# A change to a kernel

A Trainium2 kernel in raw Bass. Each change is traced through the code before it is run; then its result is given, and at the end why.

## The inputs

From the reference program:

~~~python
kernel_name = 'mk_flamingo_gated_d1_seqx_r2_1c6727'
~~~

The reference program's inputs, by name, type and shape:

~~~text
x: float32 [4, 1024, 512]
ctx_1024: float32 [4, 64, 512]
g_xattn: float32 [1]
g_ffn: float32 [1]
L0_xattn_w_q: float32 [512, 1024]
L0_xattn_w_k: float32 [512, 1024]
L0_xattn_w_v: float32 [512, 1024]
L0_xattn_w_o: float32 [1024, 512]
L0_ffn_w_gate: float32 [1536, 512]
L0_ffn_w_up: float32 [1536, 512]
L0_ffn_w_down: float32 [512, 1536]
~~~

## The kernel

This version passes the check below. Parts that the changes do not touch are left out, as marked.

~~~python
from contextlib import ExitStack
import concourse.bass as bass
from concourse import mybir
F32 = mybir.dt.float32
F32R = mybir.dt.float32r
I16 = mybir.dt.int16
U16 = mybir.dt.uint16
ALU = mybir.AluOpType
ACT = mybir.ActivationFunctionType
X = mybir.AxisListType.X
RMAX = bass.bass_isa.ReduceOp.max
P = 128
B, S, H = 4, 1024, 512
CK = 64
HEADS, HD = 16, 64
INNER = HEADS * HD
I = 1536
TOK = B * S
KT = H // P
PAIRS = HEADS // 2
IT = I // P
QT = TOK // P
BQ = S // P
# ... lines 24 to 32 left out
def at(sem, base, n):
    assert n + LEAD[sem.name] >= 1, (sem.name, n)
    return sem, base + (n + LEAD[sem.name])
# ... lines 36 to 39 left out
def flamingo_block(nc, x, ctx, g_xattn, g_ffn, w_q, w_k, w_v, w_o, w_gate, w_up, w_down, out):
    xf = x.rearrange("b s d -> (b s) d")
    cf = ctx.rearrange("b s d -> (b s) d")
    of = out.rearrange("b s d -> (b s) d")
    wsc = [[nc.dram_tensor(f"w{n}_{part}", (P, IT * 512), F32).ap() for part in ("hi", "lo")]
           for n in ("gate", "up", "down")]
    x1_d = nc.dram_tensor("x1_d", (TOK, H), F32).ap()
    xn_d = nc.dram_tensor("xn_d", (TOK, H), F32).ap()
# ... lines 48 to 50 left out
    w_src = [w_gate.rearrange("(r c p) k -> r c p k", r=ROUNDS, p=P),
             w_up.rearrange("(r c p) k -> r c p k", r=ROUNDS, p=P),
             w_down.rearrange("(r p) (c k) -> r c p k", p=P, c=3)]
    with ExitStack() as top:
        phase_sems = []
        def sb(scope, name, shape, dt):
            return scope.enter_context(nc.sbuf_tensor(name, shape, dt))
        def pb(scope, name, n=512):
            return scope.enter_context(nc.psum_tensor(name, [P, n], F32))
        def sem(name, lead=0):
            s = nc.alloc_semaphore(name=name)
            LEAD[s.name] = lead
            phase_sems.append(s)
            return s
# ... lines 65 to 72 left out
        mk = (nc, sb, pb, sem, phase_sems)
        ident = sb(top, "ident", [P, P], F32)
        mask = sb(top, "mask", [P, CK], F32)
# ... lines 76 to 81 left out
        sci = sb(top, "sci", [P, 2], I16)
        scu = sb(top, "scu", [P, 2], U16)
        (TG_X, TG_F, RAW_X, RAW_F, S_X, INV_X, S_G, INV_G, S_U, INV_U, C_F, S_F2, S_O, C_O, C_OUT,
         T0, T1, T2, T3, T4, AMAX, GPOS, GNEG, AP2, AN2) = [sc[:, n:n + 1] for n in range(25)]
        w_in = [[lasting(f"w_{n}_in{c}") for c in range(4)] for n in ("gate", "up", "down")]
        xr_in = [lasting(f"g_xr_in{n}") for n in range(2)]
# ... lines 88 to 96 stand in the diff
                wv = sb(early, "wv", [P, KT, INNER], F32)
            with ExitStack() as early:
                Ah = sb(early, "Ah", [P, KT, INNER], F32R)
                Al = sb(early, "Al", [P, KT, INNER], F32R)
            x_pair = [[sb(ff, f"xp{part}{n}", [P, KT, 512], F32R) for part in ("h", "l")] for n in range(2)]
# ... lines 102 to 114 stand in the diff
                gate_phase(mk, xn_d, xr, xr_in, pX, x_d, x_pair, gate_d, wsc, w_src, W, w_in[0], load_w, ident, S_X, INV_X, GPOS, GNEG)
            first_u = [sem(f"x_u_in{n}") for n in range(2)]
            nq = sb(ff, "nq", [P, QT, I], I16)
            up_phase(mk, x_d, x_pair, first_u, gate_d, up_d, W, w_in[1], load_w, ident, nq, umx, fmx, sci, scu, S_X,
                     (GPOS, GNEG, sc[:, 23:25], AMAX, S_G, INV_G, S_F2, C_F, S_U, INV_U), (T0, T1, T2, T3, T4))
            down_phase(mk, x_pair, first_u, up_d, x1_d, of, W, w_in[2], load_w[2], ident, nq, pmx,
                       (S_F2, S_U, INV_U, S_O, C_O, C_OUT, TG_F), (T0, T1, T2, T3))
ROUNDS = 4
def four_tiles(xn_d, T):
    return xn_d[bass.ds(T * 512, 512), :].rearrange("(q p) d -> p q d", p=P)
def turn_rows(pe, banks, rows, ident, kt):
    for q in range(4):
        mm = pe.transpose(banks[kt][:, q * P:(q + 1) * P], rows[:, q, kt * P:(kt + 1) * P], ident[:, :])
    return mm
def load_weights(eng, W, d, w_in, c):
    for part, src in zip(W, d):
# ... lines 131 to 150 stand in the diff
        self.deq_done, self.turned, self.lo_done = sem(f"{tag}_deq", NJ), sem(f"{tag}_turned", NJ), sem(f"{tag}_lo", NJ)
def blocks(ap):
    return ap.rearrange("p (b k) -> p b k", k=BLK)
def spread(ap):
    return ap.unsqueeze(2).to_broadcast([P, NBLK, BLK])
def job_load(sp, J, i, q, src):
    sp.wait_ge(*at(J.deq_done, J.R * i, q - J.NJ + 1))
    sp.sem_inc(J.apart, 1)
    sp.dma_start(J.w[q % J.NJ][:, :], src).then_inc(J.loaded[q % J.NJ], 16)
def job_scale(dve, J, i, q):
    n = q % J.NJ
    dve.wait_ge(*at(J.loaded[n], 16 * (J.R // J.NJ) * i, 16 * (q // J.NJ + 1)))
    dve.tensor_reduce(J.mx[:, n, :], blocks(J.w[n][:, :]), X, ALU.max, apply_absolute_value=True).then_inc(J.max_done, 1)
    dve.wait_ge(*at(J.max_done, J.R * i, q + 1))
    dve.tensor_scalar(J.s[:, n, :], J.mx[:, n, :], 1.0 / 7.0, TINY, ALU.mult, ALU.max).then_inc(J.scale_done, 1)
    dve.wait_ge(*at(J.scale_done, J.R * i, q + 1))
    dve.reciprocal(J.inv[:, n, :], J.s[:, n, :]).then_inc(J.inv_done, 1)
def job_divide(pool, J, i, q):
    n = q % J.NJ
    pool.wait_ge(*at(J.inv_done, J.R * i, q + 1))
    pool.tensor_tensor(blocks(J.w[n][:, :]), blocks(J.w[n][:, :]), spread(J.inv[:, n, :]), ALU.mult).then_inc(J.div_done, 1)
# ... lines 172 to 181 stand in the diff
    pe.wait_ge(*at(J.deq_done, J.R * i, q + 1))
    for kt in range(4):
# ... lines 184 to 200 stand in the diff
        if len(dst.shape) == 3:
            src = src.rearrange("p (i h) -> p i h", h=P)
        sp.dma_start(dst, src).then_inc(J.stored[n], 16)
def by_input(w, r, c):
    return [d[:, bass.ds(r * (3 * 512) + c * 512, 512)] for d in w]
def diagonal(act, t, bd, b, done):
    for a in range(2):
        rows = slice(a * 64, a * 64 + 64)
        act.activation(bd[rows, :, a * 64:a * 64 + 64], t[rows, :, bass.ds(CK * b, CK)], ACT.Copy).then_inc(done, 1)
def front_phase(mk, xf, cf, weights, shared, g_xattn, g_ffn, w_src, w_dst, load_gate, xr, xr_in, pS, pG, x1_d, xn_d, ident, mask, half,
# ... lines 211 to 219 stand in the diff
        xl = [sb(ph, f"xl{n}", [P, H], F32R) for n in range(2)]
        pr = [sb(ph, f"pr{n}", [P, INNER], F32) for n in range(2)]
        pTh = sb(ph, "pTh", [P, INNER], F32R)
        pTl = sb(ph, "pTl", [P, INNER], F32R)
        x1 = [sb(ph, f"x1{n}", [P, H], F32) for n in range(2)]
        x2 = [sb(ph, f"x2{n}", [P, H], F32) for n in range(2)]
# ... lines 226 to 231 left out
        smx = sb(ph, "smx", [P, 2, HEADS], F32)
        ssum = sb(ph, "ssum", [P, 2, HEADS], F32)
        srec = sb(ph, "srec", [P, 2, HEADS], F32)
        pT = pb(ph, "pT", 1024)
# ... lines 236 to 242 stand in the diff
            cT = sb(early, "cT", [P, KT, B * CK], F32)
        Vh = sb(ph, "Vh", [P, PAIRS, H], F32R)
        Vl = sb(ph, "Vl", [P, PAIRS, H], F32R)
        pw = [pS[0][:, 0:512], pS[0][:, 512:1024]]
        pk, pv = pS[1][:, 0:512], pS[1][:, 512:1024]
        ctx_in, wo_in, g_in = (sem(n) for n in ("ctx_in", "wo_in", "g_in"))
        wq_in, wk_in, wv_in = ([sem(f"{n}_in{r}") for r in range(2)] for n in ("wq", "wk", "wv"))
        x_in = [sem(f"x_in{n}") for n in range(BQ)]
        const_set, id_set, ctxT_ps, ctxT_sb, wqT_ps, wqT_sb, k_ps, k_sb, v_ps, v_sb, tanh_done, bd_zero = (sem(n) for n in
            ("const_set", "id_set", "ctxT_ps", "ctxT_sb", "wqT_ps", "wqT_sb", "k_ps", "k_sb", "v_ps", "v_sb", "tanh_done", "bd_zero"))
        (stats_done, mean_done, eps_done, rstd_done, xn_done, xT_ps, xh_done, xl_done,
         s_ps, max_done, sub_done, exp_done, sum_done, rec_done, prob_done,
         o_ps, x1_done, stats2_done, mean2_done, eps2_done, rstd2_done, x2_done, x2max_done) = (sem(n, 8) for n in
# ... lines 256 to 262 stand in the diff
        x1_out = [sem(f"x1_out{n}", 16) for n in range(2)]
        x2_out = [sem(f"x2_out{n}", 16) for n in range(2)]
        block = ph.enter_context(nc.Block())
        NCH = 16
        HC = INNER // 2
        def schedule(eng, step):
            for k in range(-2, 3):
                step(0, k, lambda j: j >= 0, False)
            with eng.Fori(0, B - 1) as b:
                for k in range(3, BQ + 3):
                    step(b, k, lambda j: True, True)
            for k in range(3, BQ + 3):
                step(B - 1, k, lambda j: j < BQ, False)
        def matrices(k, have):
            if k in (0, 1):
                return k, 0
            if k in (BQ, BQ + 1) and have(k):
                return k - BQ, 1
            return None, 0
        def job_at(k, jobs, delay):
            q = k - 3 - delay
            return q if jobs and 0 <= q < JB else None
        def job_src(b, q):
            q, b = q % JB, b + q // JB
            return w_src[q][bass.ds(b % 3, 1), :, :].rearrange("a p k -> (a p) k")
        def job_dst(b, q):
            return [d[:, bass.ds(q * (3 * 512) + b * 512, 512)] for d in w_dst]
        halves = [slice(h * 512, h * 512 + 512) for h in range(2)]
        def part(s, b, j, h):
            return at(s, 2 * BQ * b, 2 * j + h + 1)
        def tile(s, b, j):
            return at(s, BQ * b, j + 1)
        @block.sync
        def _(sp):
# ... lines 297 to 299 left out
            def load_x(j):
                sp.dma_start(xin[j][:, :], xf[j * P:(j + 1) * P, :]).then_inc(x_in[j], 16)
            sp.dma_start(cx[:, :, :], cf.rearrange("(t p) d -> p t d", p=P)).then_inc(ctx_in, 16)
            load(wk, w_k, wk_in, 0)
            load(wq, w_q, wq_in, 0)
            load(wk, w_k, wk_in, 1)
            load(wq, w_q, wq_in, 1)
            for j in range(2):
                load_x(j)
            for r in range(2):
                load(wv, w_v, wv_in, r)
            load_x(2)
            sp.dma_start(wo[:, :, :], w_o.rearrange("(t p) n -> p t n", p=P)).then_inc(wo_in, 16)
            for j in range(3, BQ):
                load_x(j)
            for q in range(2):
                job_load(sp, J, 0, q, w_src[q, 0, :, :])
            def step(b, k, have, jobs):
                j = k - 3
                if have(j):
                    n = j % 2
                    sp.wait_ge(*tile(x1_done, b, j))
                    sp.dma_start(x1_d[bass.ds(S * b + j * P, P), :], x1[n][:, :]).then_inc(x1_out[n], 16)
                    if have(j + BQ):
                        sp.dma_start(xin[j % BQ][:, :], xf[bass.ds(S * b + (j + BQ) * P, P), :]).then_inc(x_in[j % BQ], 16)
                    sp.wait_ge(*tile(x2_done, b, j))
                    sp.dma_start(xn_d[bass.ds(S * b + j * P, P), :], x2[n][:, :]).then_inc(x2_out[n], 16)
# ... lines 327 to 334 stand in the diff
                    if 7 <= k < 9:
                        sp.dma_start(xr[k - 7][:, :, :], four_tiles(xn_d, k - 7)).then_inc(xr_in[k - 7], 16)
                q = job_at(k, jobs, 2)
                if q is not None:
                    job_store(sp, J, b, q, job_dst(b, q))
                q = job_at(k, jobs, 1)
                if q is not None:
                    job_load(sp, J, b, q + J.NJ, job_src(b, q + J.NJ))
            schedule(sp, step)
# ... lines 344 to 350 stand in the diff
            pool.memset(ident[:, :], 0.0).then_inc(const_set, 1)
            pool.memset(mask[:, :], 0.0).then_inc(const_set, 1)
            pool.memset(half[:, 0:1], -0.5).then_inc(const_set, 1)
            pool.memset(half[:, 1:2], LN_EPS).then_inc(const_set, 1)
            pool.wait_ge(const_set, 4)
            pool.affine_select(out=ident[:, :], in_=ident[:, :], compare_op=ALU.not_equal, fill=1.0,
                               base=0, pattern=[[-1, P]], channel_multiplier=1).then_inc(id_set, 1)
            pool.affine_select(out=mask[:, :], in_=mask[:, :], compare_op=ALU.is_ge, fill=-10000.0,
# ... lines 359 to 365 stand in the diff
                pool.wait_ge(*tile(used, b, j - 2))
                pool.tensor_tensor(rs_[:, n, 0:1], mv_[:, n, 1:2], half[:, 1:2], ALU.add).then_inc(eps_s, 1)
                pool.wait_ge(*at(eps_s, 2 * BQ * b, 2 * j + 1))
                pool.tensor_tensor(rs_[:, n, 1:2], rs_[:, n, 0:1], half[:, 0:1], ALU.pow).then_inc(eps_s, 1)
                pool.wait_ge(*at(eps_s, 2 * BQ * b, 2 * j + 2))
                pool.sem_inc(apart_p, 1)
                pool.tensor_scalar(rs_[:, n, 2:3], mv_[:, n, 0:1], rs_[:, n, 1:2], -1.0, ALU.mult, ALU.mult).then_inc(rstd_s, 1)
            def step(b, k, have, jobs):
                if have(k - 3):
                    rstd(b, k - 3, mv2, rs2, mean2_done, eps2_done, rstd2_done, x2_done)
                if have(k + 2):
                    rstd(b, k + 2, mv, rs, mean_done, eps_done, rstd_done, xn_done)
                if have(k - 1):
                    j = k - 1
                    pool.wait_ge(*tile(rec_done, b, j))
                    p3 = pr[j % 2][:, :].rearrange("p (h c) -> p h c", c=CK)
                    pool.tensor_tensor(p3, p3, srec[:, j % 2, :].unsqueeze(2).to_broadcast([P, HEADS, CK]),
                                       ALU.mult).then_inc(prob_done, 1)
                q = job_at(k, jobs, 0)
                if q is not None:
# ... lines 386 to 388 left out
        def _(act):
            act.dma_start(RAW_X, g_xattn.unsqueeze(0).to_broadcast([P, 1])).then_inc(g_in, 16)
            act.dma_start(RAW_F, g_ffn.unsqueeze(0).to_broadcast([P, 1])).then_inc(g_in, 16)
            def normal(b, j, to, src, mv_, rs_, done):
                n = j % 2
                act.activation(to[n][:, :], src[:, :], ACT.Identity, bias=rs_[:, n, 2:3], scale=rs_[:, n, 1:2]).then_inc(done, 1)
            def step(b, k, have, jobs):
# ... lines 396 to 402 stand in the diff
                    for h, cs in enumerate(halves):
                        act.wait_ge(*part(pT_ps, b, j, h))
                        act.activation(pTh[:, cs], pT[:, cs], ACT.Copy).then_inc(pTh_done, 1)
                q = job_at(k, jobs, 2)
                if q is not None:
                    job_hi(act, J, b, q)
                def exponentials():
                    if have(k - 1):
                        j = k - 1
                        act.wait_ge(*tile(sub_done, b, j))
                        act.activation(pr[j % 2][:, :], pr[j % 2][:, :], ACT.Exp).then_inc(exp_done, 1)
                def high():
                    if have(k + 1):
# ... lines 416 to 418 left out
                        act.activation(xh[j % 2][:, :], pX[:, :], ACT.Copy).then_inc(xh_done, 1)
                def normals():
                    if have(k - 3):
                        j = k - 3
                        act.wait_ge(*tile(rstd2_done, b, j))
                        act.wait_ge(*at(x2_out[j % 2], 8 * BQ * b, 16 * (j // 2)))
                        act.wait_ge(*tile(x2max_done, b, j - 2))
                        normal(b, j, x2, x1[j % 2], mv2, rs2, x2_done)
                    if have(k + 2) and k + 2 >= 2:
# ... lines 428 to 430 left out
                        normal(b, j, xn, xin[j % BQ], mv, rs, xn_done)
# ... lines 432 to 434 left out
                for n in range(8) if which is not None else ():
                    if which == 0 and n == 2:
                        exponentials()
                    act.wait_ge(*at(ch_ps, NCH * b, NCH * ahead + 8 * which + n + 1))
                    if which == 0:
                        act.activation(Ah[:, n // 2, (n % 2) * 512:(n % 2 + 1) * 512], pT[:, (n % 2) * 512:(n % 2 + 1) * 512],
                                       ACT.Copy, scale=SCALE).then_inc(ch_hi, 1)
                    else:
                        act.activation(Vh[:, n, :], pT[:, (n % 2) * 512:(n % 2 + 1) * 512], ACT.Copy).then_inc(ch_hi, 1)
# ... lines 444 to 446 left out
            def copied(dst, src, ready, count, done):
                act.wait_ge(ready, count)
                act.activation(dst.rearrange("p a b -> p (a b)"), src, ACT.Copy).then_inc(done, 1)
# ... lines 450 to 453 left out
            act.activation(TG_F, RAW_F, ACT.Tanh).then_inc(tanh_done, 1)
            for r in range(ROUNDS):
                copied(kT[:, 2 * r:2 * r + 2, :], (pk, pv)[r % 2], k_ps, r + 1, k_sb)
# ... lines 457 to 462 stand in the diff
                copied(vT[:, 2 * r:2 * r + 2, :], (pk, pv)[r % 2], v_ps, r + 1, v_sb)
                if r == 1:
                    for j in range(2):
# ... lines 466 to 472 stand in the diff
            def chunk_low(b, ahead, which, n):
                dve.wait_ge(*at(ch_hi, NCH * b, NCH * ahead + 8 * which + n + 1))
                bank = pT[:, (n % 2) * 512:(n % 2 + 1) * 512]
                if which == 0:
                    cs = slice((n % 2) * 512, (n % 2 + 1) * 512)
                    dve.scalar_tensor_tensor(out=Al[:, n // 2, cs], in0=bank, scalar=SCALE, in1=Ah[:, n // 2, cs].bitcast(F32),
# ... lines 479 to 484 stand in the diff
                p3 = pr[n][:, :].rearrange("p (h c) -> p h c", c=CK)
                dve.wait_ge(*tile(s_ps, b, j))
                dve.wait_ge(*part(pT_ps, b, j - 2, 1))
                src = s3
                if j % BQ == 0:
                    dve.tensor_tensor(p3, s3, mask[:, :].unsqueeze(1).to_broadcast([P, HEADS, CK]), ALU.add).then_inc(masked, 1)
                    dve.wait_ge(masked, b + (j // BQ + 1))
# ... lines 492 to 494 left out
                dve.tensor_tensor(p3, src, smx[:, n, :].unsqueeze(2).to_broadcast([P, HEADS, CK]), ALU.subtract).then_inc(sub_done, 1)
            def statistics(b, j):
                n = j % 2
                dve.wait_ge(*at(x_in[j % BQ], 16 * b, 16 * (j // BQ + 1)))
                dve.wait_ge(*tile(mean_done, b, j - 2))
                dve.bn_stats(st[:, n, :], xin[j % BQ][:, :]).then_inc(stats_done, 1)
# ... lines 501 to 504 left out
            def residual(b, j):
                n = j % 2
                dve.wait_ge(*tile(o_ps, b, j))
                dve.wait_ge(*at(x1_out[n], 8 * BQ * b, 16 * (j // 2)))
                dve.wait_ge(*tile(x2_done, b, j - 2))
                dve.scalar_tensor_tensor(out=x1[n][:, :], in0=pO[:, :], scalar=TG_X, in1=xin[j % BQ][:, :],
                                         op0=ALU.mult, op1=ALU.add).then_inc(x1_done, 1)
# ... lines 512 to 516 left out
            def sums(b, j):
                n = j % 2
                dve.wait_ge(*tile(exp_done, b, j))
                dve.tensor_reduce(ssum[:, n, :], pr[n][:, :].rearrange("p (h c) -> p h c", c=CK), X, ALU.add).then_inc(sum_done, 1)
# ... lines 521 to 523 left out
            def largest(b, j):
                dve.wait_ge(*tile(x2_done, b, j))
                dve.tensor_reduce(xmx[:, bass.ds(BQ * b + j, 1)], x2[j % 2][:, :], X, ALU.max,
                                  apply_absolute_value=True).then_inc(x2max_done, 1)
            def step(b, k, have, jobs):
                which, ahead = matrices(k, have)
                chunks = [lambda n=n: chunk_low(b, ahead, which, n) for n in range(8)] if which is not None else []
# ... lines 531 to 533 left out
                if have(k - 2):
                    j = k - 2
                    for h, cs in enumerate(halves):
                        dve.wait_ge(*part(pTh_done, b, j, h))
                        dve.tensor_tensor(pTl[:, cs], pT[:, cs], pTh[:, cs].bitcast(F32), ALU.subtract).then_inc(pTl_done, 1)
# ... lines 539 to 544 stand in the diff
                if have(k - 1):
                    scores_down(b, k - 1)
                if not early and have(k - 3):
                    residual(b, k - 3)
                q = job_at(k, jobs, 1)
                if q is not None:
# ... lines 551 to 553 left out
                if have(k + 2) and k + 2 >= 2:
# ... lines 555 to 557 left out
                if q is not None:
                    job_scale(dve, J, b, q)
                if have(k - 1):
# ... lines 561 to 564 left out
                if have(k + 1):
# ... lines 566 to 568 left out
                    dve.tensor_tensor(xl[j % 2][:, :], pX[:, :], xh[j % 2][:, :].bitcast(F32), ALU.subtract).then_inc(xl_done, 1)
                some(2)
                if have(k - 3):
                    largest(b, k - 3)
# ... lines 573 to 578 stand in the diff
            dve.wait_ge(sx_spread, 1)
            dve.tensor_reduce(T1, pX[:, 0:P], X, ALU.max).then_inc(sx_scale, 1)
            dve.wait_ge(sx_scale, 1)
            dve.tensor_scalar(S_X, T1, 1.0 / QMAX, TINY, ALU.mult, ALU.max).then_inc(sx_scale, 1)
# ... lines 583 to 586 left out
        def _(pe):
            def chunk(b, ahead, which, n):
                pe.wait_ge(*at(ch_lo, NCH * b, NCH * ahead + 8 * which + n - 1))
                bank = pT[:, (n % 2) * 512:(n % 2 + 1) * 512]
                if which == 0:
                    if n == 0:
                        pe.wait_ge(kbd_set, 2 * b + 2 * ahead + 2)
                    for q in range(4):
                        pair = (n % 2) * 4 + q
                        mm = pe.matmul(bank[:, q * P:(q + 1) * P], wqT[:, pair, (n // 2) * P:(n // 2 + 1) * P],
# ... lines 597 to 605 stand in the diff
                j = k - 2
                if have(j):
                    pe.wait_ge(*tile(x1_done, b, j - 1))
                for p in range(PAIRS):
                    cs = slice(p * P, (p + 1) * P)
                    if have(j):
                        if p % 4 == 0:
                            pe.wait_ge(*part(pTl_done, b, j, p // 4))
                        for ps_, vs in ((pTh, Vh), (pTh, Vl), (pTl, Vh)):
                            mm = pe.matmul(pO[:, :], ps_[:, cs], vs[:, p, :],
                                           start=(p == 0 and ps_ is pTh and vs is Vh),
                                           stop=(p == PAIRS - 1 and ps_ is pTl))
                        if p == PAIRS - 1:
                            mm.then_inc(o_ps, 1)
                    if which is not None:
                        chunk(b, ahead, which, p)
            def scores(b, k):
                pe.wait_ge(*tile(xl_done, b, k))
                pe.wait_ge(*tile(sub_done, b, k - 2))
                for kt in range(KT):
                    cs = slice(kt * P, (kt + 1) * P)
                    if k % BQ == 0:
                        pe.wait_ge(*at(ch_lo, NCH * b, NCH * (k // BQ) + 2 * kt + 2))
                    for xs, As in ((xh, Ah), (xh, Al), (xl, Ah)):
                        for hf in range(2):
                            mm = pe.matmul(pS[k % 2][:, hf * 512:(hf + 1) * 512], xs[k % 2][:, cs],
                                           As[:, kt, hf * 512:(hf + 1) * 512],
                                           start=(kt == 0 and xs is xh and As is Ah),
                                           stop=(kt == KT - 1 and xs is xl))
                mm.then_inc(s_ps, 1)
            def step(b, k, have, jobs):
                which, ahead = matrices(k, have)
                if have(k - 2):
# ... lines 639 to 641 left out
                    for p in range(PAIRS):
                        if k % BQ == 2 and p % 4 == 0:
                            pe.wait_ge(*at(ch_lo, NCH * b, NCH * (k // BQ) + NCH - 1 + p // 4))
                        mm = pe.transpose(pT[:, p * P:(p + 1) * P], pr[j % 2][:, p * P:(p + 1) * P], ident[:, :])
                        if p % 4 == 3:
                            mm.then_inc(pT_ps, 1)
                def turn_x():
                    if have(k + 1):
# ... lines 650 to 653 left out
                        if q is not None:
                            pe.wait_ge(*at(J.lo_done, JB * b, q + 1))
                        for kt in range(KT):
                            mm = pe.transpose(pX[:, kt * P:(kt + 1) * P], xn[j % 2][:, kt * P:(kt + 1) * P], ident[:, :])
                        mm.then_inc(xT_ps, 1)
                if which != 0:
                    if have(k) and k >= 0:
                        scores(b, k)
                    turn_x()
                values(b, k, have)
# ... lines 664 to 667 left out
                if q is not None:
# ... lines 669 to 672 left out
            for kt in range(KT):
                for t in range(2):
                    mm = pe.transpose(pw[kt // 2][:, (kt % 2) * 256 + t * P:(kt % 2) * 256 + (t + 1) * P],
                                      cx[:, t, kt * P:(kt + 1) * P], ident[:, :])
                if kt % 2:
                    mm.then_inc(ctxT_ps, 1)
            pe.wait_ge(ctxT_sb, 2)
            def project(w, r, s_in, ready, s_ps):
# ... lines 681 to 683 left out
                for a in range(2):
                    for kt in range(KT):
                        mm = pe.matmul((pk, pv)[r % 2][:, a * 256:(a + 1) * 256], w[:, kt, (2 * r + a) * P:(2 * r + a + 1) * P],
                                       cT[:, kt, :], start=(kt == 0), stop=(kt == KT - 1))
                mm.then_inc(s_ps, 1)
            for r in range(ROUNDS):
                project(wk, r, wk_in, [(k_sb, r - 1)] if r >= 2 else [], k_ps)
# ... lines 691 to 693 left out
                for a in range(2):
                    for kt in range(KT):
                        mm = pe.transpose(pw[a][:, kt * P:(kt + 1) * P],
                                          wq[:, kt, (2 * r + a) * P:(2 * r + a + 1) * P], ident[:, :])
                    mm.then_inc(wqT_ps, 1)
            for r in range(ROUNDS):
                project(wv, r, wv_in, [(k_sb, 3 + r)] if r < 2 else [(v_sb, r - 1)], v_ps)
# ... lines 701 to 706 left out
            everywhere(pe, pX[:, 0:P], T0, ident).then_inc(sx_spread, 1)
def gate_phase(mk, xn_d, xr, xr_in, pX, x_d, x_pair, gate_d, wsc, w_src, W, w_in, load_w, ident, S_X, INV_X, GPOS, GNEG):
    nc, sb, pb, sem, sems = mk
    with ExitStack() as ph:
        Wh, Wl = W
        xh, xl = ([pair[part] for pair in x_pair] for part in range(2))
        xq = [sb(ph, f"gxq{n}", [P, KT, 512], I16) for n in range(2)]
        gmx = sb(ph, "gmx", [P, 2, FT * IT], F32)
        NS = 4
# ... lines 716 to 722 stand in the diff
        xq_done, xh_done, g_ps, g_neg = (sem(f"g_{n}") for n in ("xq", "xh", "ps", "neg"))
        xT_ps = sem("g_xT_ps", KT)
        xl_done = sem("g_xl", KT)
        g_sb, g_pos = sem("g_sb", 4), sem("g_pos", NS)
        red = sem("g_red")
        block = ph.enter_context(nc.Block())
        def job_src(i, q):
            r = i + q // JR
            q = q % JR
            if isinstance(r, int):
                return w_src[1 + q // 3][r, q % 3, :, :]
            return w_src[1 + q // 3][bass.ds(r, 1), q % 3, :, :].rearrange("a p k -> (a p) k")
        def job_dst(i, q):
            if q < 3:
                return by_input(wsc[1], i, q)
            return [d.rearrange("p (i h) -> p i h", h=H)[:, 4 * (q - 3):4 * (q - 3) + 4, bass.ds(i * P, P)] for d in wsc[2]]
        def turned(i, T, kt):
            return at(xT_ps, 2 * KT * i, KT * (T - 1) + kt + 1)
        def traffic(sp, i, last=False):
            for t in range(2):
                if not last:
                    sp.wait_ge(*at(xl_done, 2 * KT * i, KT * t + KT))
                    for part, dst in zip((xh[t], xl[t]), x_d):
                        sp.dma_start(dst[bass.ds(2 * i + t, 1), :, :].rearrange("a p k -> (a p) k"),
                                     part[:, :, :].bitcast(F32).rearrange("p k n -> p (k n)")).then_inc(x_out[t], 16)
                for it in range(IT):
# ... lines 749 to 751 left out
                    dst = gate_d[bass.ds(8 * i + 4 * t + it // 3, 1), :, (it % 3) * 512:(it % 3 + 1) * 512]
                    sp.dma_start(dst.rearrange("a p k -> (a p) k"), stage[n][:, :]).then_inc(st_out[n], 16)
                    if last and t == 1 and it in (2, 5, 8):
                        c = it // 3
                        for n in range(NJ):
                            sp.wait_ge(*at(J.stored[n], 0, 32 * (2 * c + 1)))
# ... lines 758 to 762 left out
                    if it in (2, 6, 10) and not (last and 3 * t + it // 4 + 2 >= JR):
# ... lines 764 to 769 left out
        def _(sp):
# ... lines 771 to 781 left out
            for n in range(NJ):
                sp.wait_ge(*at(J.stored[n], 0, 32 * JR * ROUNDS // NJ))
                sp.wait_ge(*at(J.loaded[n], 0, 16 * (JR * ROUNDS // NJ)))
        @block.scalar
        def _(act):
            def parts(i, T):
                n = T % 2
                for kt in range(KT):
# ... lines 790 to 792 left out
                    act.activation(xq[n][:, kt, :], pX[kt][:, :], ACT.Copy, scale=INV_X).then_inc(xq_done, 1)
            def high(i, T, kt):
                act.wait_ge(*at(xq_done, 2 * KT * i, KT * T + kt + 1))
                act.wait_ge(*at(x_out[T % 2], 32 * i, 32 * (T // 2)))
                act.activation(xh[T % 2][:, kt, :], xq[T % 2][:, kt, :], ACT.Copy).then_inc(xh_done, 1)
# ... lines 798 to 800 left out
            def evictions(i, last=False):
                for t in range(2):
                    for it in range(IT):
# ... lines 804 to 808 left out
                        act.activation(stage[n][:, :], pG[m % 3][:, :], ACT.Copy, scale=S_X).then_inc(g_sb, 1)
# ... lines 810 to 819 left out
        def _(dve):
            def low(i, T, kt):
                n = T % 2
                dve.wait_ge(*at(xh_done, 2 * KT * i, KT * T + kt + 1))
                dve.tensor_tensor(xl[n][:, kt, :], xq[n][:, kt, :], xh[n][:, kt, :].bitcast(F32), ALU.subtract).then_inc(xl_done, 1)
            for kt in range(KT):
                low(0, 0, kt)
            def extremes(i, last=False):
                for t in range(2):
                    for it in range(IT):
                        m = IT * t + it
                        dve.wait_ge(*at(g_sb, 2 * IT * i, m + 1))
                        dve.tensor_reduce(gmx[:, 1, bass.ds(2 * IT * i + m, 1)], stage[m % NS][:, :], X, ALU.min).then_inc(g_neg, 1)
                        dve.tensor_reduce(gmx[:, 0, bass.ds(2 * IT * i + m, 1)], stage[m % NS][:, :], X, ALU.max).then_inc(g_pos, 1)
# ... lines 834 to 851 left out
        def _(pool):
            head_starts(pool, sems)
            with pool.Fori(0, FT // 2) as i:
                for q in range(JR):
                    job_divide(pool, J, i, q)
        @block.tensor
        def _(pe):
            def transposes(i, T):
                n = T % 2
                pe.wait_ge(*at(xr_in[n], 16 * i, 16 * (T // 2 + 1)))
                for kt in range(KT):
                    pe.wait_ge(*at(xq_done, 2 * KT * i, KT * (T - 1) + kt + 1))
                    turn_rows(pe, pX, xr[n], ident, kt).then_inc(xT_ps, 1)
# ... lines 865 to 883 left out
def product(pe, ps, Wh, Wl, xh, xl, it, ready):
    for kt in range(KT):
        if ready:
            ready(kt)
        for Ws, xs in ((Wh, xh), (Wh, xl), (Wl, xh)):
            mm = pe.matmul(ps[:, :], Ws[:, it, kt * P:(kt + 1) * P], xs[:, kt, :],
                           start=(kt == 0 and Ws is Wh and xs is xh), stop=(kt == KT - 1 and Ws is Wl))
    return mm
def everywhere(pe, ps, column, ident):
    return pe.transpose(ps, column.to_broadcast([P, P]), ident[:, :])
def up_phase(mk, x_d, x_pair, first_u, gate_d, up_d, W, w_in, load_w, ident, nq, umx, fmx, sci, scu, S_X, cols, tmp):
    nc, sb, pb, sem, sems = mk
# ... lines 896 to 898 left out
    with ExitStack() as ph:
# ... lines 900 to 906 left out
        pU = [pb(ph, f"pU{n}") for n in range(NU)]
        pR = pb(ph, "upR")
# ... lines 909 to 915 left out
        link_s, red, spread_s, pos_sig, pos_n, pos_m, fmx_set, apart_v, apart_p = (sem(f"u_{n}") for n in
            ("link", "red", "spread", "pos_sig", "pos_n", "pos_m", "fmx_set", "apart_v", "apart_p"))
# ... lines 918 to 959 left out
        def _(pool):
            head_starts(pool, sems)
            pool.wait_ge(link_s, 4)
            for k in range(QT):
                pool.wait_ge(g_in[k % NG], 16 * (k // NG + 1))
                pool.sem_inc(apart_p, 1)
                pool.tensor_scalar(nq[:, k, :], gb[k % NG][:, :], INV_G, 0.0, ALU.mult, ALU.add).then_inc(n_done, 1)
            for k in range(QT, 2 * QT):
                if m_by_pool(k):
# ... lines 969 to 971 left out
                    pool.tensor_scalar(mb[k % NM][:, :], gb[k % NG][:, :], SIG_ONE, 0.0, ALU.mult, ALU.add).then_inc(pm_done, 1)
        @block.scalar
        def _(act):
# ... lines 975 to 982 left out
            for j in range(FT):
                for it in range(IT):
# ... lines 985 to 990 left out
                    act.activation(stage[n][:, :], pU[m % NU][:, :], ACT.Copy, scale=S_X).then_inc(u_sb, 1)
# ... lines 992 to 994 left out
        def _(dve):
# ... lines 996 to 1000 left out
            def sigmoid_int(k):
# ... lines 1002 to 1006 left out
                dve.tensor_scalar(mb[k % NM][:, :], gb[k % NG][:, :], SIG_ONE, None, ALU.mult).then_inc(m_done, 1)
            def lowest(k):
                freed(dve, k)
                dve.sem_inc(apart_v, 1)
                dve.tensor_tensor_reduce(out=mb[k % NM][:, :], in0=nq[:, k, :], in1=mb[k % NM][:, :],
                                         scale=-1.0, scalar=fmx[:, k % NG:k % NG + 1], op0=ALU.mult, op1=ALU.max,
                                         accum_out=fmx[:, k % NG:k % NG + 1]).then_inc(f_done, 1)
            def gated(k):
                freed(dve, k)
                dve.scalar_tensor_tensor(out=nq[:, k - QT, :], in0=nq[:, k - QT, :], scalar=C_F, in1=mb[k % NM][:, :],
                                         op0=ALU.mult, op1=ALU.mult).then_inc(f_done, 1)
            def scale_of_f():
# ... lines 1019 to 1023 left out
                link(dve.tensor_tensor(T4, T2, T3, ALU.mult))
                link(dve.tensor_tensor(T2, T4, T1, ALU.max))
                link(dve.tensor_scalar(T3, S_G, 1.0 / SIG_ONE, None, ALU.mult))
                link(dve.tensor_tensor(T4, T2, T3, ALU.mult))
                link(dve.tensor_scalar(S_F2, T4, 1.0 / QMAX, TINY, ALU.mult, ALU.max))
                link(dve.reciprocal(T2, S_F2))
                link(dve.tensor_tensor(C_F, T2, T3, ALU.mult))
# ... lines 1031 to 1033 left out
            link(dve.tensor_scalar(S_G, AMAX, 1.0 / QMAX, TINY, ALU.mult, ALU.max))
# ... lines 1035 to 1037 left out
            dve.tensor_scalar(sci[:, 0:1], GMAX, INV_G, None, ALU.mult).then_inc(pos_n, 1)
            dve.wait_ge(pos_sig, 1)
            dve.tensor_scalar(scu[:, 0:1], T3, SIG_ONE, None, ALU.mult).then_inc(pos_m, 1)
# ... lines 1041 to 1089 left out
def down_phase(mk, x_pair, first_u, up_d, x1_d, of, W, w_in, load_w, ident, nq, pmx, cols, tmp):
    nc, sb, pb, sem, sems = mk
    S_F2, S_U, INV_U, S_O, C_O, C_OUT, TG_F = cols
    T0, T1, T2, T3 = tmp
    with ExitStack() as dn:
# ... lines 1095 to 1102 left out
        def integers(act, g):
            act.wait_ge(u_in[g % 2], 16 * (g // 2 + 1))
            act.activation(ui[g % 2][:, :], ub[g % 2][:, :], ACT.Copy, scale=INV_U).then_inc(ui_done, 1)
        with ExitStack() as ph:
# ... lines 1107 to 1114 left out
            pmx_set, apart, link_s, red, spread_s = (sem(f"x_{n}") for n in ("pmx_set", "apart", "link", "red", "spread"))
# ... lines 1116 to 1131 left out
            def _(act):
                for k, g in enumerate(ORDER):
# ... lines 1134 to 1136 left out
                    act.activation(xui[k % NI][:, :], xub[k % NB], ACT.Abs if by_act(k) else ACT.Copy, scale=INV_U).then_inc(xui_done, 1)
# ... lines 1138 to 1187 left out
        with ExitStack() as ph:
# ... lines 1189 to 1231 left out
            def _(act):
                def high(g):
                    if g >= 2:
                        act.wait_ge(d_ps, consumed(g - 2))
                    for a, (lo, hi) in enumerate(pieces(g)):
                        act.wait_ge(o_done, g + 3 if g else a + 1)
                        act.activation(oh[g % 2][:, lo:hi], oq[g % 2][:, lo:hi], ACT.Copy).then_inc(oh_done, 1)
# ... lines 1239 to 1245 left out
            def _(dve):
                def finish(g):
# ... lines 1248 to 1252 left out
                    dve.scalar_tensor_tensor(out=yo[n][:, :], in0=pD[4 * (g // 4 % 2) + g % 4][:, :], scalar=C_OUT, in1=xr[n],
                                             op0=ALU.mult, op1=ALU.add).then_inc(y_done, 1)
                def quantize(g):
# ... lines 1256 to 1259 left out
                    for lo, hi in pieces(g):
                        dve.scalar_tensor_tensor(out=oq[n][:, lo:hi], in0=nq[:, g, lo:hi], scalar=C_O,
                                                 in1=ui[n][:, lo:hi], op0=ALU.mult, op1=ALU.mult).then_inc(o_done, 1)
                def low(g):
                    n = g % 2
                    for a, (lo, hi) in enumerate(pieces(g)):
                        dve.wait_ge(oh_done, g + 3 if g else a + 1)
                        dve.tensor_tensor(ol[n][:, lo:hi], oq[n][:, lo:hi], oh[n][:, lo:hi].bitcast(F32),
                                          ALU.subtract).then_inc(ol_done, 1 if g == 0 else 3)
# ... lines 1269 to 1279 left out
            def _(pe):
                def matmuls(t, c, a, qs):
                    n, it = c % 2, 3 * c + a
                    for q in qs:
                        cs = slice(a * 512 + q * P, a * 512 + (q + 1) * P)
                        for os_, Ws in ((oh, Wh), (oh, Wl), (ol, Wh)):
                            mm = pe.matmul(pD[4 * t + q][:, :], os_[n][:, cs], Ws[:, it, :],
# ... lines 1287 to 1289 left out
                with pe.Fori(0, FT // 2) as i:
                    for t in range(2):
                        pe.wait_ge(*at(y_done, 8 * i, 4 * t - 4))
                        for c in range(4):
                            pe.wait_ge(w_in[c], 32)
                            if c < 3:
                                for a in range(3):
                                    pe.wait_ge(*at(ol_done, 24 * i, 12 * t + 3 * c + a + 1))
                                    mm = matmuls(t, c, a, range(4))
                                mm.then_inc(d_ps, 1)
                            else:
                                pe.wait_ge(*at(ol_done, 24 * i, 12 * t + 12))
                                for q in range(4):
                                    for a in range(3):
                                        mm = matmuls(t, c, a, [q])
                                    mm.then_inc(d_ps, 1)
# ... lines 1306 to 1322 left out
~~~

## The check

Each version is built for the chip and then run in the instruction-level simulator with its race detector on. The run must end, and the outputs must be finite and agree with the reference within bounds. A version can fail by a data race, a semaphore race, a deadlock, NaN or inf, wrong values, a read of memory that it has not written, or a refusal by the build. The simulator fills memory that was never written with NaN and refuses most reads of bytes that still belong to an earlier tile. The race detector takes semaphore waits and drains, with what follows from them, as order. Queue order serves between TensorE's matmuls and transposes, except in the row-tile case below; on another engine it does not order a compute instruction's write after an earlier compute instruction's read, whatever the distance. It also counts as data races, when nothing orders them, two engines on one PSUM bank and 32-partition quadrant, reads included; two matmuls from different row tiles of one tiling mode into one bank and quadrant; and two Pool instructions in which different Q7 cores both read or both write the same 16 partitions, the cores being counted from each operand's start partition. A wait on an engine's compute instruction covers its earlier compute instructions. Most reads of SBUF or PSUM bytes last written under another tensor's name are refused, padding included.

## Change 1, to the kernel above

~~~diff
--- before.py
+++ after.py
@@ -88,9 +88,10 @@
         with ExitStack() as ff:
             with ExitStack() as early:
                 wqT = sb(early, "wqT", [P, PAIRS, H], F32)
-                wo = sb(early, "wo", [P, PAIRS, H], F32)
-                kT = sb(early, "kT", [P, PAIRS, B * CK], F32)
-                vT = sb(early, "vT", [P, PAIRS, B * CK], F32)
+                woh = sb(early, "woh", [P, PAIRS, H], F32R)
+                with ExitStack() as raw:
+                    wo = sb(raw, "wo", [P, PAIRS, H], F32)
+                wol = sb(early, "wol", [P, PAIRS, H], F32R)
             W = [sb(ff, f"W{part}", [P, IT, 512], F32R) for part in ("h", "l")]
             with ExitStack() as early:
                 wk = sb(early, "wk", [P, KT, INNER], F32)
@@ -102,13 +103,14 @@
             load_w = [lambda eng, c, d=d, s=s: load_weights(eng, W, d, s, c) for d, s in zip(wsc, w_in)]
             with ExitStack() as rows:
                 with ExitStack() as early:
-                    kbd = sb(early, "kbd", [P, PAIRS, P], F32)
-                    vbd = sb(early, "vbd", [P, PAIRS, P], F32)
+                    kT = sb(early, "kT", [P, PAIRS, B * CK], F32)
+                    vbdh = sb(early, "vbdh", [P, PAIRS, P], F32R)
+                    vbdl = sb(early, "vbdl", [P, PAIRS, P], F32R)
                 xr = [sb(rows, f"xr{n}", [P, 4, H], F32) for n in range(2)]
                 with ExitStack() as early:
                     pS = [pb(early, f"pS{n}", 1024) for n in range(2)]
                 pX = [pb(rows, f"gpX{n}") for n in range(KT)]
-                front_phase(mk, xf, cf, (w_q, w_k, w_v, w_o), (wqT, wo, kT, vT, kbd, vbd, wk, wv, Ah, Al), g_xattn, g_ffn, w_src[0], wsc[0],
+                front_phase(mk, xf, cf, (w_q, w_k, w_v, w_o), (wqT, woh, wo, wol, kT, vbdh, vbdl, wk, wv, Ah, Al), g_xattn, g_ffn, w_src[0], wsc[0],
                             load_w[0], xr, xr_in, pS, pX, x1_d, xn_d, ident, mask, half, xmx,
                             (TG_X, TG_F, RAW_X, RAW_F, S_X, INV_X, T0, T1))
                 release_sems()
@@ -131,20 +133,20 @@
         eng.dma_start(part[:, 3 * c:3 * c + 3, :].bitcast(F32),
                       src.rearrange("p (i k) -> p i k", k=512)[:, 3 * c:3 * c + 3, :]).then_inc(w_in[c], 16)
 class Jobs:
-    def __init__(self, mk, ph, tag, R, NJ, bank):
+    def __init__(self, mk, ph, tag, R, NJ, NO, bank):
         nc, sb, pb, sem, _ = mk
-        self.R, self.NJ = R, NJ
+        self.R, self.NJ, self.NO = R, NJ, NO
         self.w = [sb(ph, f"{tag}w{n}", [P, 512], F32) for n in range(NJ)]
-        self.q = [sb(ph, f"{tag}q{n}", [P, 512], I16) for n in range(NJ)]
+        self.q = [sb(ph, f"{tag}q{n}", [P, 512], I16) for n in range(NO)]
         self.d = [sb(ph, f"{tag}d{n}", [P, 512], F32) for n in range(NJ)]
-        self.hi = [sb(ph, f"{tag}hi{n}", [P, 512], F32R) for n in range(NJ)]
-        self.lo = [sb(ph, f"{tag}lo{n}", [P, 512], F32R) for n in range(NJ)]
+        self.hi = [sb(ph, f"{tag}hi{n}", [P, 512], F32R) for n in range(NO)]
+        self.lo = [sb(ph, f"{tag}lo{n}", [P, 512], F32R) for n in range(NO)]
         self.mx = sb(ph, f"{tag}mx", [P, NJ, NBLK], F32)
         self.s = sb(ph, f"{tag}s", [P, NJ, NBLK], F32)
         self.inv = sb(ph, f"{tag}inv", [P, NJ, NBLK], F32)
         self.bank = bank
         self.loaded = [sem(f"{tag}_loaded{n}") for n in range(NJ)]
-        self.stored = [sem(f"{tag}_stored{n}", 32) for n in range(NJ)]
+        self.stored = [sem(f"{tag}_stored{n}", 32) for n in range(NO)]
         self.max_done, self.scale_done, self.inv_done, self.div_done, self.int_done, self.hi_done = (
             sem(f"{tag}_{n}") for n in ("max", "scale", "inv", "div", "int", "hi"))
         self.apart = sem(f"{tag}_apart")
@@ -172,10 +174,10 @@
 def job_integer(dve, J, i, q):
     n = q % J.NJ
     dve.wait_ge(*at(J.div_done, J.R * i, q + 1))
-    dve.tensor_scalar(J.q[n][:, :], J.w[n][:, :], 1.0, None, ALU.mult).then_inc(J.int_done, 1)
+    dve.tensor_scalar(J.q[q % J.NO][:, :], J.w[n][:, :], 1.0, None, ALU.mult).then_inc(J.int_done, 1)
     dve.wait_ge(*at(J.int_done, J.R * i, q + 1))
     dve.wait_ge(*at(J.turned, J.R * i, q - J.NJ + 1))
-    dve.tensor_tensor(blocks(J.d[n][:, :]), blocks(J.q[n][:, :]), spread(J.s[:, n, :]), ALU.mult).then_inc(J.deq_done, 1)
+    dve.tensor_tensor(blocks(J.d[n][:, :]), blocks(J.q[q % J.NO][:, :]), spread(J.s[:, n, :]), ALU.mult).then_inc(J.deq_done, 1)
 def job_turn(pe, J, i, q, ident):
     n, m = q % J.NJ, q % len(J.bank)
     pe.wait_ge(*at(J.lo_done, J.R * i, q - len(J.bank) + 1))
@@ -184,17 +186,17 @@
         mm = pe.transpose(J.bank[m][:, kt * P:(kt + 1) * P], J.d[n][:, kt * P:(kt + 1) * P], ident[:, :])
     mm.then_inc(J.turned, 1)
 def job_hi(act, J, i, q):
-    n, m = q % J.NJ, q % len(J.bank)
-    act.wait_ge(*at(J.stored[n], 32 * (J.R // J.NJ) * i, 32 * (q // J.NJ)))
+    n, m = q % J.NO, q % len(J.bank)
+    act.wait_ge(*at(J.stored[n], 32 * (J.R // J.NO) * i, 32 * (q // J.NO)))
     act.wait_ge(*at(J.turned, J.R * i, q + 1))
     act.activation(J.hi[n][:, :], J.bank[m][:, :], ACT.Copy).then_inc(J.hi_done, 1)
 def job_lo(dve, J, i, q):
-    n, m = q % J.NJ, q % len(J.bank)
-    dve.wait_ge(*at(J.stored[n], 32 * (J.R // J.NJ) * i, 32 * (q // J.NJ)))
+    n, m = q % J.NO, q % len(J.bank)
+    dve.wait_ge(*at(J.stored[n], 32 * (J.R // J.NO) * i, 32 * (q // J.NO)))
     dve.wait_ge(*at(J.hi_done, J.R * i, q + 1))
     dve.tensor_tensor(J.lo[n][:, :], J.bank[m][:, :], J.hi[n][:, :].bitcast(F32), ALU.subtract).then_inc(J.lo_done, 1)
 def job_store(sp, J, i, q, dsts):
-    n = q % J.NJ
+    n = q % J.NO
     sp.wait_ge(*at(J.lo_done, J.R * i, q + 1))
     for part, dst in zip((J.hi[n], J.lo[n]), dsts):
         src = part[:, :].bitcast(F32)
@@ -211,9 +213,11 @@
                 xmx, cols):
     nc, sb, pb, sem, sems = mk
     w_q, w_k, w_v, w_o = weights
-    wqT, wo, kT, vT, kbd, vbd, wk, wv, Ah, Al = shared
+    wqT, woh, wo, wol, kT, vbdh, vbdl, wk, wv, Ah, Al = shared
     TG_X, TG_F, RAW_X, RAW_F, S_X, INV_X, T0, T1 = cols
     with ExitStack() as ph:
+        vT = sb(ph, "vT", [P, PAIRS, B * CK], F32)
+        kbd = sb(ph, "kbd", [P, PAIRS, P], F32)
         xin = [sb(ph, f"xin{n}", [P, H], F32) for n in range(BQ)]
         xn = [sb(ph, f"xn{n}", [P, H], F32) for n in range(2)]
         xh = [sb(ph, f"xh{n}", [P, H], F32R) for n in range(2)]
@@ -236,7 +240,7 @@
         pX = pb(ph, "pX")
         pO = pb(ph, "pO")
         JB = 4
-        J = Jobs(mk, ph, "pj", JB, 2, [pX])
+        J = Jobs(mk, ph, "pj", JB, 2, 1, [pX])
         with ExitStack() as early:
             wq = sb(early, "wq", [P, KT, INNER], F32)
             cx = sb(early, "cx", [P, 2, H], F32)
@@ -256,7 +260,8 @@
             """stats mean eps rstd xn xT_ps xh xl s_ps max sub exp sum rec prob
                o_ps x1 stats2 mean2 eps2 rstd2 x2 x2max""".split())
         pT_ps, pTh_done, pTl_done = (sem(n, 16) for n in ("pT_ps", "pTh", "pTl"))
-        kbd_set, vbd_set = sem("kbd_set"), sem("vbd_set")
+        kbd_set, vbd_hi, vbd_lo = sem("kbd_set"), sem("vbd_hi"), sem("vbd_lo")
+        wo_hi, wo_lo, vbd_zero = sem("wo_hi"), sem("wo_lo"), sem("vbd_zero")
         apart_p = sem("apart_p")
         masked, apart, sx_red, sx_spread, sx_scale = (sem(n) for n in ("masked", "apart", "sx_red", "sx_spread", "sx_scale"))
         ch_ps, ch_hi, ch_lo = sem("ch_ps"), sem("ch_hi"), sem("ch_lo", 2)
@@ -327,8 +332,8 @@
                 if not jobs and b == B - 1:
                     if k == 3:
                         sp.wait_ge(ch_ps, NCH * B)
+                        sp.wait_ge(*at(J.stored[0], 0, 32 * 12))
                         for n in range(2):
-                            sp.wait_ge(*at(J.stored[n], 0, 32 * 12 // J.NJ))
                             sp.wait_ge(*at(x2_out[n], 0, 16 * BQ // 2))
                     if 3 <= k < 7:
                         load_gate(sp, k - 3)
@@ -344,7 +349,6 @@
             for n in range(2):
                 sp.wait_ge(*at(x1_out[n], 0, 16 * QT // 2))
                 sp.wait_ge(*at(x2_out[n], 0, 16 * QT // 2))
-                sp.wait_ge(*at(J.stored[n], 0, 32 * 12 // J.NJ))
                 sp.wait_ge(*at(J.loaded[n], 0, 16 * (12 // J.NJ + 1)))
         @block.gpsimd
         def _(pool):
@@ -359,7 +363,7 @@
                                base=0, pattern=[[-1, CK]], channel_multiplier=1).then_inc(id_set, 1)
             head_starts(pool, sems)
             pool.memset(kbd[:, :, :], 0.0).then_inc(bd_zero, 1)
-            pool.memset(vbd[:, :, :], 0.0).then_inc(bd_zero, 1)
+            pool.memset(pr[0][:, :], 0.0).then_inc(bd_zero, 1)
             def rstd(b, j, mv_, rs_, mean_s, eps_s, rstd_s, used):
                 n = j % 2
                 pool.wait_ge(*tile(mean_s, b, j))
@@ -396,7 +400,7 @@
                 which, ahead = matrices(k, have)
                 if k == 5 and have(BQ):
                     diagonal(act, kT, kbd, b + 1, kbd_set)
-                    diagonal(act, vT, vbd, b + 1, vbd_set)
+                    diagonal(act, vT, vbdh, b + 1, vbd_hi)
                 if have(k - 2):
                     j = k - 2
                     act.wait_ge(*tile(o_ps, b, j - 1))
@@ -457,6 +461,7 @@
                 for a in range(2):
                     copied(wqT[:, 2 * r + a:2 * r + a + 1, :], pw[a], wqT_ps, 2 * r + a + 1, wqT_sb)
             act.wait_ge(bd_zero, 2)
+            act.activation(vbdh[:, :, :].rearrange("p a b -> p (a b)"), pr[0][:, :], ACT.Copy).then_inc(vbd_zero, 1)
             act.wait_ge(k_sb, ROUNDS)
             diagonal(act, kT, kbd, 0, kbd_set)
             for r in range(ROUNDS):
@@ -466,7 +471,10 @@
                         act.wait_ge(*tile(rstd_done, 0, j))
                         normal(0, j, xn, xin[j], mv, rs, xn_done)
             act.wait_ge(v_sb, ROUNDS)
-            diagonal(act, vT, vbd, 0, vbd_set)
+            diagonal(act, vT, vbdh, 0, vbd_hi)
+            act.wait_ge(wo_in, 16)
+            for r in range(ROUNDS):
+                act.activation(woh[:, 2 * r:2 * r + 2, :], wo[:, 2 * r:2 * r + 2, :], ACT.Copy).then_inc(wo_hi, 1)
             schedule(act, step)
         @block.vector
         def _(dve):
@@ -479,6 +487,12 @@
                                              op0=ALU.mult, op1=ALU.subtract).then_inc(ch_lo, 1)
                 else:
                     dve.tensor_tensor(Vl[:, n, :], bank, Vh[:, n, :].bitcast(F32), ALU.subtract).then_inc(ch_lo, 1)
+            def diagonal_low(b):
+                for a in range(2):
+                    rows = slice(a * 64, a * 64 + 64)
+                    dve.wait_ge(*at(vbd_hi, 2 * b, a + 1))
+                    dve.tensor_tensor(vbdl[rows, :, a * 64:a * 64 + 64], vT[rows, :, bass.ds(CK * b, CK)],
+                                      vbdh[rows, :, a * 64:a * 64 + 64].bitcast(F32), ALU.subtract).then_inc(vbd_lo, 1)
             def scores_down(b, j):
                 n = j % 2
                 s3 = pS[n][:, :].rearrange("p (h c) -> p h c", c=CK)
@@ -539,6 +553,8 @@
                 q = job_at(k, jobs, 2)
                 if q is not None:
                     job_lo(dve, J, b, q)
+                if k == 7 and have(BQ):
+                    diagonal_low(b + 1)
                 early = which is not None or not have(BQ)
                 if early and have(k - 3):
                     residual(b, k - 3)
@@ -573,6 +589,12 @@
                 some(8)
             for j in range(2):
                 statistics(0, j)
+            dve.wait_ge(bd_zero, 2)
+            dve.tensor_copy(vbdl[:, :, :].rearrange("p a b -> p (a b)"), pr[0][:, :]).then_inc(vbd_zero, 1)
+            diagonal_low(0)
+            for r in range(ROUNDS):
+                dve.wait_ge(wo_hi, r + 1)
+                dve.tensor_tensor(wol[:, 2 * r:2 * r + 2, :], wo[:, 2 * r:2 * r + 2, :], woh[:, 2 * r:2 * r + 2, :].bitcast(F32), ALU.subtract).then_inc(wo_lo, 1)
             schedule(dve, step)
             dve.wait_ge(*at(x2max_done, 0, QT))
             dve.tensor_reduce(T0, xmx[:, :], X, ALU.max).then_inc(sx_red, 1)
@@ -597,9 +619,10 @@
                                        kbd[:, pair, :], start=True, stop=True)
                 else:
                     if n == 0:
-                        pe.wait_ge(vbd_set, 2 * b + 2 * ahead + 2)
-                        pe.wait_ge(wo_in, 16)
-                    mm = pe.matmul(bank, vbd[:, n, :], wo[:, n, :], start=True, stop=True)
+                        pe.wait_ge(vbd_lo, 2 * b + 2 * ahead + 2)
+                        pe.wait_ge(wo_lo, ROUNDS)
+                    for vs, ws in ((vbdh, woh), (vbdh, wol), (vbdl, woh)):
+                        mm = pe.matmul(bank, vs[:, n, :], ws[:, n, :], start=(vs is vbdh and ws is woh), stop=vs is vbdl)
                 mm.then_inc(ch_ps, 1)
             def values(b, k, have):
                 which, ahead = matrices(k, have)
@@ -716,7 +739,7 @@
         stage = [sb(ph, f"gst{n}", [P, 512], F32) for n in range(NS)]
         JR = 6
         NJ = 3
-        J = Jobs(mk, ph, "gj", JR, NJ, [pb(ph, "gjbank")])
+        J = Jobs(mk, ph, "gj", JR, NJ, NJ, [pb(ph, "gjbank")])
         pG = [pb(ph, f"gpG{n}") for n in range(3)]
         x_out = [sem(f"g_x_out{n}", 32) for n in range(2)]
         st_out = [sem(f"g_st_out{n}", 16) for n in range(NS)]
~~~

### Trace

1. The hunks, in diff order.
- SBUF pool: `woh` is new, `wo` moves to a scope `raw`, and `wol` is allocated after `raw` closes. `kT` takes the old place of `kbd`/`vbd`, beside `vbdh` and `vbdl`.
- `Jobs` takes `NO`: `q`, `hi`, `lo` and `stored` count `NO`. `job_integer`, `job_hi`, `job_lo` and `job_store` index by it.
- Front phase: `vT` and `kbd` go into `ph`; `J` has NJ=2, NO=1. Semaphores `vbd_hi`, `vbd_lo`, `wo_hi`, `wo_lo`, `vbd_zero` are new.
- SP: one wait on `stored[0]` at k=3, and the tail wait is removed.
- Pool: the memset of `vbd` becomes a memset of `pr[0]`.
- ACT: zeros copied to `vbdh`, diagonals into `vbdh`, four `woh` copies.
- DVE: zeros to `vbdl`, `diagonal_low`, four `wol` subtractions.
- PE: V chunks use three F32R products. The gate phase passes NO=3.

2. Does aliasing break `wo`? `wqT`, `woh` and `wo`/`wol` are 16 KiB each, 48 KiB, which is the size of `W`. `wol` takes the bytes of the freed `wo`. In round r, ACT reads `wo[:, 2r:2r+2]` and increments `wo_hi`; DVE does `wait_ge(wo_hi, r + 1)`, reads the same range as `wo` and writes it as `wol`. In round 0, DVE writes pairs 0-1 while ACT may read pairs 2-3: disjoint. Round 3 is the same on pairs 6-7. Each element is overwritten at its own address by the instruction that reads it. The `wo` DMA precedes this by `wo_in`, 16. No later read uses the name `wo`. Closed.

3. Are the later tenants ordered? `W` is loaded after `ch_ps >= 64`. PE's V chunks wait `wo_lo >= 4` and `vbd_lo`, which cover the DVE and, through `wo_hi` and `vbd_hi`, the ACT accesses. `xr[0]` covers `kT` and `xr[1]` covers `vbdh`/`vbdl`; their DMAs come at k=7 and 8, behind the same wait. The last read of `kT` is at b=2, before `kbd_set`, which PE waits for. Closed.

4. Does `ph` still fit? Outside it: 48 KiB for `W`, 32 for `x_pair`, 16 for `xr`, 98,304 bytes in all. Inside: `vT` 8192, `kbd` 4096, `xin` 16384, `xn`, `xh`, `xl` 12288, `pr` 8192, `pTh` and `pTl` 8192, `x1` and `x2` 8192, giving 65,536. `J` holds 4096 + 1024 + 4096 + 2048 + 2048 = 13,312. `Vh` and `Vl` are 32,768; `wq`, `cx` and `cT` under them need only 24,576. The sum is 209,920 of about 212,992, leaving 3072. Known small buffers are `ident` 512, `mask` 256, `smx`/`ssum`/`srec` 384, about 100 for `sc`, and 8 for `sci`/`scu`. The shapes of `umx`, `pmx`, `xmx`, the statistics buffers and `NBLK` are left out. Growth is 12 KiB less 5 KiB. The printed part fits; the margin is thin. PSUM stays at 4+2+1+1 banks.

5. One slot in `J`: can `job_integer(q)` overwrite `J.q[0]` while the dequantize of q-1 reads it? It waits `div_done` q+1, which follows `inv_done` q+1. Independently, `job_lo(q-1)`, printed earlier in the DVE step, waits `hi_done` of q-1; ACT's `job_hi` waited `turned`, and PE's turn waited `deq_done` of q-1. The call of `job_integer` is left out. If it follows `job_lo` in its step, the second chain closes this.

6. `hi` and `lo`: `stored[0]` has lead 32 and gets 32 per job. For i=0, q=0 the wait is 32. For i=0, q=3 it is 128, after stores 0 to 2. For i=1, q=0 it is 160, after all four; for i=2, q=3 it is 384, after eleven. SP waited `lo_done` before each store, so the DVE read of `hi` is covered too. The final wait is 384+32=416 for twelve jobs. It precedes the removed tail wait in SP's queue, so the removal loses nothing.

7. Could that wait hang? ACT at step k needs the store of q-1, issued by SP in step k-1. Before it SP needs `x1_done` and `x2_done` of tile k-4, produced by DVE and ACT in their step k-1. No cycle. The gate phase has NO=NJ and keeps its numbers.

8. Zeroing `vbdh`: Pool clears `pr[0]`; ACT waits `bd_zero >= 2` and copies it. `diagonal(..., 0, vbd_hi)` follows `wait_ge(v_sb, ROUNDS)`, whose increments are ACT's own later copies, so the zero copy is finished. Later writes of `pr[0]` by `scores_down` wait `s_ps`, which follows `kbd_set` from ACT and `xl_done` from DVE; both zero reads are covered.

9. Zeroing `vbdl`: `tensor_copy` writes all of it, then `diagonal_low(0)` writes two quarters over it. The only wait between is `vbd_hi`, and nothing printed makes ACT wait for that copy; `vbd_zero` is never waited. This is a write after a write on DVE alone. The check denies queue order to a write after a read; it says nothing direct on two writes. The Trainium skill describes the Vector queue as strict FIFO and says that the next op starts when the pipe has emptied, but warns that this is no visibility fence for a read. Both write through one pipeline and nothing reads between. The risk remains open, though small values of it cannot be excluded.

10. Later blocks: at k=5 ACT writes `vbdh` for b+1. The previous PE and DVE reads are covered, since ACT waited `ch_ps` of the preceding V chunks and PE waited `vbd_lo` before them. At k=7 DVE waits `vbd_hi` 2(b+1)+1 and +2, and writes `vbdl` after PE's reads, through `ch_hi`. PE at k=9 waits `vbd_lo` 2b+4. For b=0 that is 4, reached after `diagonal_low(1)`. For b=2 it is 8, the last value.

11. Startup deadlock: DVE waits `vbd_hi` and `wo_hi`. ACT reaches them after `rstd_done` for tiles 0 and 1, whose statistics DVE issued before, and after PE projections whose printed waits name only ACT copies and DMAs. No cycle is printed.

12. Operands: `diagonal_low` has both inputs at partition 0 or both at 64, same quadrant. The F32R operands are written as F32R by ACT or DVE. The start flag is on `vbdh`/`woh` only and stop is on `vbdl`; each bank holds one group of 512 columns. hi·hi + hi·lo + lo·hi drops only lo·lo, as the scores already do, so values hold. Off-diagonal parts of both halves are zero.

13. The forecast is a pass. The riskiest new access is the `wol` write over `wo`, closed by `dve.wait_ge(wo_hi, r + 1)`. Remaining doubts are the unwaited rewrite of `vbdl` (a race if the detector counts it), then the roughly 3 KiB left for small buffers.

Verdict before the run: it passes the check (chance of passing: 66 in 100).

### Result

The version failed with a data race.

~~~text
RaceCondition: Single-core race (core 0)
WRITE(vbdl) without proper synchronization with prior op WRITE(vbdl) which is DVE instruction #5, but this WRITE is only synchronized with DVE instructions through #4.
Prior Instruction I-1356 : DVE TensorCopy wait:S[bd_zero]>=2 out=[dt.float32r@vbdl_set:[[1024, 128], [1, 1024]]] in=[dt.float32@pr0_set:[[1024, 128], [1, 1024]]]  update:S[vbd_zero]++1
Current Instruction I-1358 : DVE TensorTensor wait:S[vbd_hi]>=1 out=[dt.float32r@vbdl_set:[[1024, 64], [128, 8], [1, 64]]] in=[dt.float32@vT_set:[[2048, 64], [256, 8], [1, 64]], dt.float32@vbdh_set:[[1024, 64], [128, 8], [1, 64]]] op=AluOpType.subtract  update:S[vbd_lo]++1
~~~

## Trying a fix

Step 9 left this rewrite open: I-1356 is `dve.tensor_copy` into `vbdl`, DVE #5, and I-1358 is the first write of `diagonal_low(0)`, ordered only through #4. A DVE wait on `vbd_zero` must stand between; count 2 includes the copy whichever engine increments first.

~~~diff
--- before.py
+++ after.py
@@ -592,4 +592,5 @@
             dve.wait_ge(bd_zero, 2)
             dve.tensor_copy(vbdl[:, :, :].rearrange("p a b -> p (a b)"), pr[0][:, :]).then_inc(vbd_zero, 1)
+            dve.wait_ge(vbd_zero, 2)
             diagonal_low(0)
             for r in range(ROUNDS):
~~~

Only the zero copies of ACT and DVE increment `vbd_zero`, once each, so count 2 puts `tensor_copy` before both quarter writes. ACT's copy precedes the `vbd_hi` increments that DVE awaits anyway, so no new cycle appears. On ACT, `v_sb` already orders the matching rewrite of `vbdh`; later rewrites of `vbdl` follow `ch_hi`. No space is added. The doubt left is a later fault hidden by this early stop, perhaps around the single job slot. Chance of passing: 85 in 100.

The patched version passed the check.

The run confirms that ordering the zero copy before `diagonal_low(0)` clears the check; the patched version was not run on a chip. It cures the fault and gives up no part of the change: `vbd_hi` already follows ACT's copy. The cause's "must stand between" is too strong: the same wait on ACT before `diagonal(act, vT, vbdh, 0, vbd_hi)` would also order the pair, through `vbd_hi`. That version was not run.

## Why change 1 failed

The rule is in the check's text: waits and drains are order, and among compute instructions queue order serves only between TensorE's matmuls and transposes, except for two matmuls from different row tiles of one tiling mode into one bank and quadrant. Before the change Pool zeroed `vbd`, and ACT's `act.wait_ge(bd_zero, 2)` preceded its diagonal writes.

For the chip the case is unclear: the Trainium skill's VectorE page shows stale same-engine reads after writes, and the pair here is two writes.

The trace in hindsight. Step 9 had the exact pair and the unwaited `vbd_zero`, yet step 13 forecast a pass. Step 9 is right that the check "says nothing direct on two writes", but the check names waits and drains as order and among compute instructions grants queue order to TensorE alone, so the appeal to a strict FIFO and one write pipeline could not close the pair. That step also says that "the next op starts when the pipe has emptied"; the VectorE page adds that a next op that is not held starts earlier.

Step 9 had also found that the one wait between, on `vbd_hi`, is not shown to cover the copy. ACT's printed waits before its `vbd_hi` increments are on `bd_zero`, `wqT_ps`, `k_ps`, `k_sb`, `v_ps`, `rstd_done` and `v_sb`, and none of them is shown to follow the DVE copy. Step 8 made this very test for `vbdh`, where `v_sb` covered ACT's own zero copy.

Step 13 also ranked the `wol` write over `wo` as the riskiest access, although step 2 had closed it with `wo_hi`; the patched version passes with that write unchanged. The byte totals of step 4 and the semaphore counts of steps 6 and 10 recount correctly.

To carry over. When two writes of the same bytes come to stand on one engine other than TensorE, as when a buffer's zeroing moves onto the engine that later overwrites part of it, look for a wait or a drain that covers the first write, because among compute instructions the check grants queue order to TensorE alone.
